# Two transformer layers, each an attention and a feed-forward block, in float32

A Trainium2 kernel in Tile, and a series of changes to it. Each change is traced through the code, then its result is given.

`layers` records every operation of all batches as an `Op` with an engine, a duration and the `Buf` objects it reads and writes; `issue` then emits them greedily by earliest start and priority. A `Buf` takes a place of its tag from `places` at its first operation and returns it when its last has been emitted, so a later user of that place stands later in program order, and semaphores are derived from that order. Batch stages run on PE, ACT, DVE and POOL, with loads on SP and, for some weights, POOL. The first call runs the weight products of `stage_ffn1` in `F32R` with activations split in two parts and sets `flag` from the low 12 bits of the gate, up and down weights; the second call repeats all work in `F32` when `flag` is positive. The checked inputs have `S` = `D` = 512 and an inner width of 1408, so `KT` and `NT` are 4 and `NI` is 11.

## The inputs

The reference program's inputs, by name, type and shape:

~~~text
L0_attn_x: float32 [8, 512, 512]
L0_ffn_factors: float32 [8, 512, 512]
L0_ffn_bias: float32 [512]
L1_attn_norm_scale: float32 [512]
L1_attn_split_scale: float32 [512]
L1_attn_Wq: float32 [512, 512]
L1_attn_Wk: float32 [128, 512]
L1_attn_Wv: float32 [128, 512]
L1_attn_Wo: float32 [512, 512]
L1_ffn_gate_w: float32 [1408, 512]
L1_ffn_up_w: float32 [1408, 512]
L1_ffn_down_w: float32 [512, 1408]
L1_ffn_gate_s: float32 [1408]
L1_ffn_up_s: float32 [1408]
L1_ffn_down_s: float32 [512]
~~~

## The kernel

This version passes the check below.

~~~python
import math
from contextlib import ExitStack
import concourse.bass as bass
import concourse.tile as tile
from concourse import mybir
from concourse._compat import with_exitstack
from concourse.bass import ts
from concourse.masks import make_identity
F32 = mybir.dt.float32
F32R = mybir.dt.float32r
I32 = mybir.dt.int32
AF = mybir.ActivationFunctionType
ALU = mybir.AluOpType
AX = mybir.AxisListType
P = 128
LOW = 0xFFF
LN_EPS = 1e-5
RMS_EPS = 1e-8
class Buf:
    __slots__ = ("tag", "n", "t", "left", "end", "writers", "readers")
    count = 0
    def __init__(self, tag):
        self.tag = tag
        self.n = Buf.count
        Buf.count += 1
        self.t = None
        self.left = 0
        self.end = 0.0
        self.writers = {}
        self.readers = {}
class Op:
    __slots__ = ("eng", "dur", "lat", "fn", "bufs", "succ", "wait", "prio", "ready", "n", "table")
class Recorder:
    LAT = {"PE": 0.25, "ACT": 0.22, "DVE": 0.12, "POOL": 0.15, "SP": 2.2}
    def __init__(self):
        self.ops = []
        self.prio = 0.0
    def add(self, eng, dur, fn, reads=(), writes=(), room=(), after=(), table=None, lat=None):
        op = Op()
        op.eng, op.dur, op.fn, op.table = eng, dur, fn, table
        op.lat = self.LAT[eng] if lat is None else lat
        op.prio = self.prio
        op.succ, op.wait, op.ready = [], 0, 0.0
        op.n = len(self.ops)
        before = set(after)
        bufs = set(room)
        for ref in reads:
            b, k = ref if isinstance(ref, tuple) else (ref, None)
            bufs.add(b)
            for part, w in b.writers.items():
                if k is None or part is None or part == k:
                    before.add(w)
            b.readers.setdefault(k, []).append(op)
        for ref in writes:
            b, k = ref if isinstance(ref, tuple) else (ref, None)
            bufs.add(b)
            for part, w in b.writers.items():
                if k is None or part is None or part == k:
                    before.add(w)
            for part, rs in b.readers.items():
                if k is None or part is None or part == k:
                    before.update(rs)
            if k is None:
                b.writers, b.readers = {None: op}, {}
            else:
                b.writers[k] = op
                b.readers[k] = []
        before.discard(op)
        op.bufs = sorted(bufs, key=lambda b: b.n)
        for b in op.bufs:
            b.left += 1
        op.wait = len(before)
        for o in sorted(before, key=lambda o: o.n):
            o.succ.append(op)
        self.ops.append(op)
        return op
    def issue(self, places, slack=0.1):
        free = {tag: [(0.0, i, t) for i, t in enumerate(ts_)] for tag, ts_ in places.items()}
        clock = dict.fromkeys(self.LAT, 0.0)
        table = None
        ready = {e: [] for e in self.LAT}
        for op in self.ops:
            if not op.wait:
                ready[op.eng].append(op)
        left = len(self.ops)
        order = []
        def start(op):
            at = max(op.ready, clock[op.eng])
            need = {}
            for b in op.bufs:
                if b.t is None:
                    need[b.tag] = need.get(b.tag, 0) + 1
            for tag, n in need.items():
                f = free[tag]
                if len(f) < n:
                    return None
                at = max(at, f[n - 1][0])
            if op.table is not None and op.table != table:
                at += 1.3
            return at
        while left:
            best = None
            for e, ops in ready.items():
                able = [(s, op.prio, op.n, op) for op in ops if (s := start(op)) is not None]
                if not able:
                    continue
                first = min(able)[0]
                pick = min((p, n, s, op) for s, p, n, op in able if s <= first + slack)
                if best is None or (pick[2], pick[1]) < best[:2]:
                    best = (pick[2], pick[1], pick[3])
            if best is None:
                stuck = sorted(
                    (op.prio, e, [b.tag for b in op.bufs if b.t is None])
                    for e, ops in ready.items()
                    for op in ops
                )
                raise RuntimeError(f"no operation can start, for want of buffers: {stuck[:12]}")
            at, _, op = best
            e = op.eng
            ready[e].remove(op)
            for b in op.bufs:
                if b.t is None:
                    _, _, b.t = free[b.tag].pop(0)
            if op.table is not None:
                table = op.table
            clock[e] = at + op.dur
            end = at + op.dur + op.lat
            op.fn()
            left -= 1
            for b in op.bufs:
                b.left -= 1
                b.end = max(b.end, end)
                if not b.left:
                    free[b.tag].append((b.end, len(order), b.t))
                    free[b.tag].sort(key=lambda x: x[:2])
            order.append(at)
            for o in op.succ:
                o.wait -= 1
                o.ready = max(o.ready, end)
                if not o.wait:
                    ready[o.eng].append(o)
        return clock
@with_exitstack
def sandwich_kernel(
    ctx: ExitStack,
    tc: tile.TileContext,
    x_in: bass.AP,
    factors: bass.AP,
    ffn_bias: bass.AP,
    norm_scale: bass.AP,
    split_scale: bass.AP,
    wq_t: bass.AP,
    wk_t: bass.AP,
    wv_t: bass.AP,
    wo_t: bass.AP,
    gate_t: bass.AP,
    up_t: bass.AP,
    down_t: bass.AP,
    gate_s: bass.AP,
    up_s: bass.AP,
    down_s: bass.AP,
    out: bass.AP,
):
    nc = tc.nc
    keep = ctx.enter_context(tc.tile_pool(name="keep", bufs=1))
    flag = keep.tile([1, 1], I32, tag="flag", name="flag")
    data = (
        x_in,
        factors,
        ffn_bias,
        norm_scale,
        split_scale,
        wq_t,
        wk_t,
        wv_t,
        wo_t,
        gate_t,
        up_t,
        down_t,
        gate_s,
        up_s,
        down_s,
        out,
    )
    layers(tc, *data, flag)
    low_bits = nc.values_load(
        flag[:, :],
        min_val=0,
        max_val=P * LOW,
        skip_runtime_bounds_check_because="it is a sum of P numbers from 0 to LOW",
    )
    with tc.If(low_bits > 0):
        layers(tc, *data, None)
@with_exitstack
def layers(
    ctx: ExitStack,
    tc: tile.TileContext,
    x_in,
    factors,
    ffn_bias,
    norm_scale,
    split_scale,
    wq_t,
    wk_t,
    wv_t,
    wo_t,
    gate_t,
    up_t,
    down_t,
    gate_s,
    up_s,
    down_s,
    out,
    flag,
):
    split = flag is not None
    nc = tc.nc
    B, S, D = x_in.shape
    R = factors.shape[0]
    INTER = gate_t.shape[1]
    DH = 64
    G = 2
    NT = S // P
    KT = D // P
    NI = INTER // P
    NPAIR = D // (G * DH)
    CUTS = [(0, 6), (6, NI)]
    pool = ctx.enter_context(tc.tile_pool(name="sb", bufs=1))
    psum = ctx.enter_context(tc.tile_pool(name="ps", bufs=1, space=bass.MemoryType.PSUM))
    def one(tag, shape, dtype=F32):
        return pool.tile(shape, dtype, tag=tag, name=tag)
    def several(tag, n, shape, dtype=F32):
        return [one(f"{tag}{i}", shape, dtype) for i in range(n)]
    FAST = F32R if split else F32
    BIG = [P, KT, D]
    places = {
        "x": several("x", 11, [P, D]),
        "big": several("big", 7, BIG),
        "kv": several("kv", 2, [P, S]),
        "e": several("e", 4, [P, S]),
        "z": several("z", 4, [P, D]),
        "row": several("row", 3, [P, D]),
        **{f"u{i}": several(f"u{i}", 1, [P, D - (i + 1) * P]) for i in range(KT - 1)},
        "rT": several("rT", 2, [P, KT, P]),
        "sig": several("sig", 2, [P, S]),
        "ws": several("ws", 4, [P, KT, P]),
        "wgu": several("wgu", 4, [P, KT, P], FAST),
        **{f"hd{c}": several(f"hd{c}", 1, [P, hi - lo, S]) for c, (lo, hi) in enumerate(CUTS)},
        "hl": several("hl", 2, BIG, FAST),
        "st": several("st", 16, [P, 6]),
        "mv": several("mv", 24, [P, 2]),
        "ve": several("ve", 24, [P, 1]),
        "rstd": several("rstd", 24, [P, 1]),
        "s1": several("s1", 24, [P, 1]),
        "f": [psum.tile([P, D], F32, tag=f"f{i}", name=f"f{i}") for i in range(5)],
        "g": [psum.tile([P, D], F32, tag=f"g{i}", name=f"g{i}") for i in range(3)],
    }
    ident = one("ident", [P, P])
    make_identity(nc, ident)
    half = one("half", [P, 1])
    nc.gpsimd.memset(half, 0.5)
    mhalf = one("mhalf", [P, 1])
    nc.gpsimd.memset(mhalf, -0.5)
    ones = one("ones", [P, 1])
    nc.gpsimd.memset(ones, 1.0)
    def flat(t):
        return t[:, :, :].rearrange("p k n -> p (k n)")
    def blocks(t):
        return t[:, :].rearrange("p (k q) -> p k q", q=P)
    rec = Recorder()
    add = rec.add
    class Fixed(Buf):
        __slots__ = ()
        def __init__(self, name, shape, dtype=F32):
            super().__init__(name)
            places[name] = [one(name, shape, dtype)]
    def load(buf, src, part=None, us=0.85, view=lambda t: t[:, :], after=()):
        def go():
            nc.sync.dma_start(view(buf.t), src)
        return add("SP", us, go, writes=[buf if part is None else (buf, part)], after=after)
    fsum = Fixed("fsum", BIG)
    bias_bc = Fixed("bias_bc", [P, D])
    ds_bc = Fixed("ds_bc", [P, D])
    ns = Fixed("ns", [P, KT])
    ss = Fixed("ss", [P, KT])
    nsss = Fixed("nsss", [P, KT])
    gs = Fixed("gs", [P, NI])
    us_ = Fixed("us", [P, NI])
    wd = Fixed("wd", [P, NI, D], FAST)
    def load_short(buf, src, us, part=None, view=lambda t: t[:, :], after=()):
        ref = buf if part is None else (buf, part)
        if split:
            add(
                "POOL",
                1.2,
                lambda: nc.gpsimd.dma_start(view(buf.t), src),
                writes=[ref],
                after=after,
                lat=3.0,
            )
        else:
            add("SP", us, lambda: nc.sync.dma_start(view(buf.t), src), writes=[ref], after=after)
    def staging():
        bufs = [Buf(f"hd{c}") for c in range(len(CUTS))]
        while True:
            for buf, (lo, hi) in zip(bufs, CUTS):
                for j in range(hi - lo):
                    yield buf, j
    def load_fixed():
        rec.prio = 0.15
        slots = staging()
        for kt in range(KT):
            rec.prio = 0.15 + 0.01 * kt
            load(fsum, factors[0, ts(kt, P), :], part=kt, view=lambda t, kt=kt: t[:, kt, :])
            for r in range(1, R):
                f, j = next(slots)
                load(f, factors[r, ts(kt, P), :], part=j, view=lambda t, j=j: t[:, j, :])
                def go(f=f, j=j, kt=kt):
                    d = fsum.t[:, kt, :]
                    nc.vector.tensor_tensor(d, d, f.t[:, j, :], ALU.add)
                add("DVE", 0.69, go, reads=[(f, j)], writes=[(fsum, kt)])
        load(bias_bc, ffn_bias.partition_broadcast(P))
        rec.prio = 0.3
        load(ns, norm_scale, us=0.45)
        load(ss, split_scale, us=0.45)
        def go():
            nc.vector.tensor_tensor(nsss.t[:, :], ns.t[:, :], ss.t[:, :], ALU.mult)
        add("DVE", 0.16, go, reads=[ns, ss], writes=[nsss])
        rec.prio = 0.95
        load(gs, gate_s, us=0.45)
        load(us_, up_s, us=0.45)
        for c in range(NI):
            load_short(wd, down_t[ts(c, P), :], 0.85, c, lambda t, c=c: t[:, c, :])
        load(ds_bc, down_s.partition_broadcast(P))
    def look_at_low_bits():
        low, most, total = Buf("z"), Buf("s1"), Buf("f")
        rec.prio = 1.0
        bits = lambda: low.t[:, :].bitcast(I32)
        add("DVE", 0.3, lambda: nc.vector.memset(bits(), 0), writes=[low])
        slots = staging()
        pieces = [(w, c) for w in (gate_t, up_t, down_t) for c in range(NI)]
        for n, (w, c) in enumerate(pieces):
            rec.prio = 1.0 + 0.01 * n
            raw, j = next(slots)
            if w is down_t:
                load(raw, w[ts(c, P), :], part=j, view=lambda t, j=j: t[:, j, :])
            else:
                load(
                    raw,
                    w[:, ts(c, P)].rearrange("(k p) n -> p k n", p=P),
                    part=j,
                    view=lambda t, j=j: blocks(t[:, j, :]),
                )
            def gather(raw=raw, j=j):
                nc.vector.tensor_tensor(
                    bits(), bits(), raw.t[:, j, :].bitcast(I32), ALU.bitwise_or
                )
            add("DVE", 0.69, gather, reads=[(raw, j)], writes=[low])
        def masked():
            nc.vector.tensor_scalar(bits(), bits(), LOW, None, ALU.bitwise_and)
            nc.vector.tensor_reduce(most.t[:, :], bits(), AX.X, ALU.max)
        add("DVE", 1.3, masked, writes=[low, most])
        def summed():
            nc.tensor.matmul(total.t[0:1, 0:1], most.t[:, :], ones, start=True, stop=True)
        add("PE", 0.2, summed, reads=[most], writes=[total])
        add("DVE", 0.16, lambda: nc.vector.tensor_copy(flag[:, :], total.t[0:1, 0:1]), reads=[total])
    def load_slice(tag, src, c, after=()):
        buf = Buf(tag)
        how = load_short if tag == "wgu" else load
        how(
            buf,
            src[:, ts(c, P)].rearrange("(k p) n -> p k n", p=P),
            us=0.9,
            view=lambda t: t[:, :, :],
            after=after,
        )
        return buf
    def ref(r):
        return r[0]
    def buf_of(r):
        return r[0][0] if isinstance(r[0], tuple) else r[0]
    def ap(r):
        return r[1](buf_of(r).t)
    def whole(b):
        return (b, lambda t: t[:, :])
    def part(b, k):
        return ((b, k), lambda t, k=k: t[:, k, :])
    def moments(src, us=0.67):
        st, mv, ve, rstd = Buf("st"), Buf("mv"), Buf("ve"), Buf("rstd")
        add(
            "DVE",
            us,
            lambda: nc.vector.bn_stats(st.t[:, :], ap(src)),
            reads=[ref(src)],
            writes=[st],
            room=[mv, ve, rstd],
        )
        add("DVE", 0.17, lambda: nc.vector.bn_aggr(mv.t[:, :], st.t[:, :]), reads=[st], writes=[mv])
        add(
            "POOL",
            0.24,
            lambda: nc.gpsimd.tensor_scalar(ve.t[:, :], mv.t[:, 1:2], LN_EPS, None, ALU.add),
            reads=[mv],
            writes=[ve],
        )
        add(
            "POOL",
            0.59,
            lambda: nc.gpsimd.tensor_tensor(rstd.t[:, :], ve.t[:, :], mhalf, ALU.pow),
            reads=[ve],
            writes=[rstd],
        )
        return mv, rstd
    def normalize(dst, src, mv, rstd, us=0.6, room=(), after=()):
        def go():
            nc.vector.tensor_scalar(
                ap(dst), ap(src), mv.t[:, 0:1], rstd.t[:, :], ALU.subtract, ALU.mult
            )
        add("DVE", us, go, reads=[ref(src), mv, rstd], writes=[ref(dst)], room=room, after=after)
    def layernorm(dst, src, us=0.6):
        mv, rstd = moments(src)
        normalize(dst, src, mv, rstd, us)
        return mv, rstd
    def add_layernorm(xt, src, us=0.6):
        y = buf_of(src) if buf_of(src).tag == "z" else Buf("z")
        layernorm(whole(y), src, us)
        add(
            "POOL",
            1.26,
            lambda: nc.gpsimd.tensor_tensor(ap(xt), ap(xt), y.t[:, :], ALU.add),
            reads=[y],
            writes=[ref(xt)],
        )
    def mm(bank, n, us, go, reads, tag="f", room=()):
        return add("PE", us, go, reads=reads, writes=[bank], room=room)
    def softmax_row(sc, e):
        nmax, tot, rtot = Buf("s1"), Buf("s1"), Buf("s1")
        add(
            "DVE",
            0.68,
            lambda: nc.vector.tensor_reduce(nmax.t[:, :], sc.t[:, :], AX.X, ALU.max, negate=True),
            reads=[sc],
            writes=[nmax],
        )
        add(
            "ACT",
            0.9,
            lambda: nc.scalar.activation(
                e.t[:, :], sc.t[:, :], AF.Exp, bias=nmax.t[:, :], accum_out=tot.t[:, :]
            ),
            reads=[sc, nmax],
            writes=[e, tot],
            table="exp",
        )
        add(
            "DVE",
            0.16,
            lambda: nc.vector.reciprocal(rtot.t[:, :], tot.t[:, :]),
            reads=[tot],
            writes=[rtot],
        )
        add(
            "DVE",
            0.48,
            lambda: nc.vector.tensor_scalar(e.t[:, :], e.t[:, :], rtot.t[:, :], None, ALU.mult),
            reads=[rtot],
            writes=[e],
        )
    def transpose_to(dst, src, copy="ACT", room=()):
        pt = Buf("f")
        def go():
            for c in range(KT):
                nc.tensor.transpose(blocks(pt.t)[:, c, :], ap(src)[:, ts(c, P)], ident)
        add("PE", 0.54, go, reads=[ref(src)], writes=[pt], room=[buf_of(dst), *room])
        if copy == "ACT":
            add("ACT", 0.58, lambda: nc.scalar.copy(ap(dst), blocks(pt.t)), reads=[pt], writes=[ref(dst)])
        elif copy == "DVE":
            add(
                "DVE",
                0.69,
                lambda: nc.vector.tensor_copy(ap(dst), blocks(pt.t)),
                reads=[pt],
                writes=[ref(dst)],
            )
        return pt
    def column(b, t):
        return ((b, t), lambda tt, t=t: tt[:, :, ts(t, P)])
    def stage_attn0(x, at):
        xn, xnT, wT = Buf("big"), Buf("big"), Buf("big")
        rec.prio = at
        for t in range(NT):
            mv, rstd = moments(whole(x[t]))
            normalize(part(xn, t), whole(x[t]), mv, rstd, room=[xnT, wT])
            transpose_to(column(xnT, t), part(xn, t))
        upper = []
        for i in range(KT):
            rec.prio = at + 0.02 * (i + 1)
            e = Buf("e")
            sc = Buf("f")
            def gram(i=i, sc=sc):
                for j in range(i):
                    nc.tensor.transpose(sc.t[:, ts(j, P)], upper[j].t[:, ts(i - j - 1, P)], ident)
                for t in range(NT):
                    nc.tensor.matmul(
                        sc.t[:, i * P :],
                        xn.t[:, t, ts(i, P)],
                        xn.t[:, t, i * P :],
                        start=(t == 0),
                        stop=(t == NT - 1),
                    )
            u = Buf(f"u{i}") if i + 1 < KT else None
            mm(sc, 4, 3.45 - 0.75 * i, gram, [xn, *upper], room=[e, u] if u else [e])
            if u is not None:
                add(
                    "ACT",
                    0.5 - 0.1 * i,
                    lambda i=i, u=u, sc=sc: nc.scalar.copy(
                        u.t[:, :], sc.t[:, (i + 1) * P :]
                    ),
                    reads=[sc],
                    writes=[u],
                )
                upper.append(u)
            softmax_row(sc, e)
            transpose_to(column(wT, i), whole(e))
        for t in range(NT):
            rec.prio = at + 0.1 + 0.02 * t
            po = Buf("f")
            def context(t=t, po=po):
                for j in range(KT):
                    nc.tensor.matmul(
                        po.t[:, :],
                        xnT.t[:, j, ts(t, P)],
                        wT.t[:, j, :],
                        start=(j == 0),
                        stop=(j == KT - 1),
                    )
            mm(po, 4, 3.45, context, [(xnT, t), wT])
            add_layernorm(whole(x[t]), whole(po), 0.8)
    def stage_ffn0(x, at):
        for t in range(NT):
            rec.prio = at + 0.02 * t
            xn = Buf("row")
            layernorm(whole(xn), whole(x[t]))
            xnT = Buf("rT")
            transpose_to((xnT, lambda tt: tt[:, :, :]), whole(xn))
            po = Buf("f")
            def mixed(po=po, xnT=xnT):
                for kt in range(KT):
                    nc.tensor.matmul(
                        po.t[:, :],
                        xnT.t[:, kt, :],
                        fsum.t[:, kt, :],
                        start=(kt == 0),
                        stop=(kt == KT - 1),
                    )
            mm(po, 4, 3.45, mixed, [xnT, fsum])
            z = Buf("z")
            add(
                "DVE",
                0.69,
                lambda po=po, z=z: nc.vector.scalar_tensor_tensor(
                    z.t[:, :], po.t[:, :], 1.0 / math.sqrt(R), bias_bc.t[:, :], ALU.mult, ALU.add
                ),
                reads=[po, bias_bc],
                writes=[z],
            )
            add_layernorm(whole(x[t]), whole(z))
    def stage_attn1(x, at):
        hT, qT = Buf("big"), Buf("big")
        stats = []
        first = None
        for t in range(NT):
            rec.prio = at + 0.02 * t
            xn, h = Buf("row"), Buf("row")
            mv, rstd = Buf("mvl"), Buf("rstdl")
            st, ve = Buf("st"), Buf("ve")
            src = whole(x[t])
            add(
                "DVE",
                0.67,
                lambda st=st, src=src: nc.vector.bn_stats(st.t[:, :], ap(src)),
                reads=[ref(src)],
                writes=[st],
            )
            o = add(
                "DVE",
                0.17,
                lambda st=st, mv=mv: nc.vector.bn_aggr(mv.t[:, :], st.t[:, :]),
                reads=[st],
                writes=[mv],
            )
            first = first or o
            add(
                "POOL",
                0.24,
                lambda mv=mv, ve=ve: nc.gpsimd.tensor_scalar(
                    ve.t[:, :], mv.t[:, 1:2], LN_EPS, None, ALU.add
                ),
                reads=[mv],
                writes=[ve],
            )
            add(
                "POOL",
                0.59,
                lambda ve=ve, rstd=rstd: nc.gpsimd.tensor_tensor(
                    rstd.t[:, :], ve.t[:, :], mhalf, ALU.pow
                ),
                reads=[ve],
                writes=[rstd],
            )
            normalize(whole(xn), src, mv, rstd, room=[h])
            stats.append((mv, rstd))
            ssq, nrm, den, rden = Buf("s1"), Buf("s1"), Buf("s1"), Buf("s1")
            add(
                "ACT",
                0.85,
                lambda h=h, xn=xn, ssq=ssq: nc.scalar.activation(
                    h.t[:, :], xn.t[:, :], AF.Square, accum_out=ssq.t[:, :]
                ),
                reads=[xn],
                writes=[h, ssq],
            )
            add(
                "POOL",
                0.58,
                lambda nrm=nrm, ssq=ssq: nc.gpsimd.tensor_tensor(
                    nrm.t[:, :], ssq.t[:, :], half, ALU.pow
                ),
                reads=[ssq],
                writes=[nrm],
            )
            add(
                "DVE",
                0.16,
                lambda den=den, nrm=nrm: nc.vector.tensor_scalar(
                    den.t[:, :], nrm.t[:, :], D**-0.5, RMS_EPS, ALU.mult, ALU.add
                ),
                reads=[nrm],
                writes=[den],
            )
            add(
                "DVE",
                0.16,
                lambda den=den, rden=rden: nc.vector.reciprocal(rden.t[:, :], den.t[:, :]),
                reads=[den],
                writes=[rden],
            )
            add(
                "DVE",
                0.49,
                lambda h=h, xn=xn, rden=rden: nc.vector.tensor_scalar(
                    h.t[:, :], xn.t[:, :], rden.t[:, :], None, ALU.mult
                ),
                reads=[xn, rden],
                writes=[h],
            )
            pt = transpose_to(column(hT, t), whole(h), copy=None, room=[qT])
            def scaled(t=t, pt=pt):
                for kt in range(KT):
                    nc.scalar.mul(
                        hT.t[:, kt, ts(t, P)], blocks(pt.t)[:, kt, :], nsss.t[:, kt : kt + 1]
                    )
            add("ACT", 1.25, scaled, reads=[pt, nsss], writes=[(hT, t)])
        rec.prio = at + 0.08
        wk = load_slice("ws", wk_t, 0, after=[first])
        wv = load_slice("ws", wv_t, 0, after=[first])
        kT, v = Buf("kv"), Buf("kv")
        pk = Buf("f")
        def keys():
            for kt in range(KT):
                nc.tensor.matmul(
                    pk.t[:, :], wk.t[:, kt, :], hT.t[:, kt, :], start=(kt == 0), stop=(kt == KT - 1)
                )
        mm(pk, 4, 3.45, keys, [wk, hT])
        add("ACT", 0.58, lambda: nc.scalar.copy(kT.t[:, :], pk.t[:, :]), reads=[pk], writes=[kT])
        pv = Buf("f")
        def values():
            for t in range(NT):
                for kt in range(KT):
                    nc.tensor.matmul(
                        blocks(pv.t)[:, t, :],
                        hT.t[:, kt, ts(t, P)],
                        wv.t[:, kt, :],
                        start=(kt == 0),
                        stop=(kt == KT - 1),
                    )
        mm(pv, 16, 3.8, values, [wv, hT])
        add("ACT", 0.58, lambda: nc.scalar.copy(v.t[:, :], pv.t[:, :]), reads=[pv], writes=[v])
        for i in range(NPAIR):
            rec.prio = at + 0.09 + 0.05 * i
            wq = load_slice("ws", wq_t, i, after=[first])
            pq = Buf("f")
            def queries(wq=wq, pq=pq):
                for kt in range(KT):
                    nc.tensor.matmul(
                        pq.t[:, :],
                        wq.t[:, kt, :],
                        hT.t[:, kt, :],
                        start=(kt == 0),
                        stop=(kt == KT - 1),
                    )
            asked = mm(pq, 4, 3.45, queries, [wq, hT], room=[qT])
            add(
                "ACT",
                0.6,
                lambda i=i, pq=pq: nc.scalar.mul(qT.t[:, i, :], pq.t[:, :], DH**-0.5),
                reads=[pq],
                writes=[(qT, i)],
            )
        wos = []
        for i in range(NPAIR):
            aT = [Buf("big") for _ in range(G)]
            for s in range(NT):
                rec.prio = at + 0.1 + 0.05 * i + 0.01 * s
                es = [Buf("e") for _ in range(G)]
                scs = [Buf("f") for _ in range(G)]
                def scores(i=i, s=s, scs=scs):
                    for g in range(G):
                        gp = ts(g, DH)
                        nc.tensor.matmul(
                            scs[g].t[:, :],
                            qT.t[gp, i, ts(s, P)],
                            kT.t[gp, :],
                            start=True,
                            stop=True,
                        )
                add("PE", 1.15, scores, reads=[(qT, i), kT], writes=scs, room=[*es, *aT])
                for g in range(G):
                    softmax_row(scs[g], es[g])
                    transpose_to(column(aT[g], s), whole(es[g]), copy=("ACT", "DVE")[g])
            rec.prio = at + 0.1 + 0.05 * i + 0.045
            po = Buf("f")
            def values_of(aT=aT, po=po):
                for t in range(NT):
                    for g in range(G):
                        gp = ts(g, DH)
                        nc.tensor.matmul(
                            po.t[gp, :],
                            v.t[:, t * P + g * DH : t * P + (g + 1) * DH],
                            aT[g].t[:, t, :],
                            start=(t == 0),
                            stop=(t == NT - 1),
                        )
            attended = mm(po, 8, 4.0, values_of, [*aT, v])
            wos.append(Buf("ws"))
            load(wos[i], wo_t[ts(i, P), :], view=flat, after=[asked])
            add(
                "ACT",
                0.58,
                lambda i=i, po=po: nc.scalar.copy(qT.t[:, i, :], po.t[:, :]),
                reads=[po],
                writes=[(qT, i)],
            )
        for t in range(NT):
            rec.prio = at + 0.32 + 0.01 * t
            po = Buf("f")
            def projected(t=t, po=po):
                for i in range(NPAIR):
                    nc.tensor.matmul(
                        po.t[:, :],
                        qT.t[:, i, ts(t, P)],
                        flat(wos[i].t),
                        start=(i == 0),
                        stop=(i == NPAIR - 1),
                    )
            mm(po, 4, 3.45, projected, [qT, *wos])
            xn = Buf("row")
            normalize(whole(xn), whole(x[t]), *stats[t], after=[attended])
            z = Buf("z")
            last = add(
                "DVE",
                0.69,
                lambda po=po, z=z, xn=xn: nc.vector.tensor_tensor(
                    z.t[:, :], po.t[:, :], xn.t[:, :], ALU.add
                ),
                reads=[po, xn],
                writes=[z],
            )
            add_layernorm(whole(x[t]), whole(z))
        return last
    def in_parts(dsts, src, reads, us):
        lead = dsts[0]
        add(
            "ACT",
            us,
            lambda: nc.scalar.copy(ap(lead), src()),
            reads=reads,
            writes=[ref(lead)],
        )
        if split:
            rest = dsts[1]
            add(
                "DVE",
                us + 0.1,
                lambda: nc.vector.tensor_tensor(
                    ap(rest), src(), ap(lead).bitcast(F32), ALU.subtract
                ),
                reads=[*reads, ref(lead)],
                writes=[ref(rest)],
            )
    def stage_ffn1(x, b, at, after):
        PASS = 0.215 if split else 0.86
        xs = [Buf("hl") for _ in range(1 + split)]
        for t in range(NT):
            rec.prio = at + 0.01 * t
            xn = Buf("row")
            mv, rstd = moments(whole(x[t]))
            normalize(whole(xn), whole(x[t]), mv, rstd, room=xs)
            pt = transpose_to(column(xs[0], t), whole(xn), copy=None, room=xs)
            in_parts([column(d, t) for d in xs], lambda pt=pt: blocks(pt.t), [pt], 0.6)
        hds = [Buf(f"hd{c}") for c in range(len(CUTS))]
        for c, (lo, hi) in enumerate(CUTS):
            for it in range(lo, hi):
                rec.prio = at + 0.05 + 0.02 * it
                sig = Buf("sig")
                hd = part(hds[c], it - lo)
                pg, pu = Buf("g"), Buf("g")
                wg = load_slice("wgu", gate_t, it, after=[after])
                wu = load_slice("wgu", up_t, it, after=[after])
                def product(bank, w):
                    def go():
                        n = 0
                        for kt in range(KT):
                            for d in xs:
                                nc.tensor.matmul(
                                    bank.t[:, :],
                                    w.t[:, kt, :],
                                    d.t[:, kt, :],
                                    start=(n == 0),
                                    stop=(n == KT * len(xs) - 1),
                                )
                                n += 1
                    return go
                us = PASS * KT * len(xs)
                mm(pg, 4, us, product(pg, wg), [wg, *xs], room=[hds[c]])
                mm(pu, 4, us, product(pu, wu), [wu, *xs])
                gsc = lambda it=it: gs.t[:, it : it + 1]
                usc = lambda it=it: us_.t[:, it : it + 1]
                add(
                    "ACT",
                    0.69,
                    lambda sig=sig, pg=pg, gsc=gsc: nc.scalar.activation(
                        sig.t[:, :], pg.t[:, :], AF.Sigmoid, scale=gsc()
                    ),
                    reads=[pg, gs],
                    writes=[sig],
                    table="sig",
                )
                add(
                    "DVE",
                    0.75,
                    lambda sig=sig, pg=pg, gsc=gsc: nc.vector.scalar_tensor_tensor(
                        sig.t[:, :], pg.t[:, :], gsc(), sig.t[:, :], ALU.mult, ALU.mult
                    ),
                    reads=[pg, gs],
                    writes=[sig],
                )
                add(
                    "DVE",
                    0.75,
                    lambda sig=sig, pu=pu, usc=usc, hd=hd: nc.vector.scalar_tensor_tensor(
                        ap(hd), pu.t[:, :], usc(), sig.t[:, :], ALU.mult, ALU.mult
                    ),
                    reads=[pu, us_, sig],
                    writes=[ref(hd)],
                )
        for t in range(NT):
            po = Buf("g")
            for c, (lo, hi) in enumerate(CUTS):
                rec.prio = at + 0.3 + 0.02 * t + 0.01 * c
                n = hi - lo
                if split:
                    hl = Buf("hl")
                    half_of = lambda k, hl=hl, n=n: (
                        (hl, k),
                        lambda tt, k=k, n=n: flat(tt)[:, k * KT * D // 2 :][
                            :, : n * P
                        ].rearrange("p (i q) -> p i q", q=P),
                    )
                    src = lambda c=c, t=t: hds[c].t[:, :, ts(t, P)]
                    in_parts([half_of(0), half_of(1)], src, [hds[c]], 0.85)
                    ops = [half_of(0), half_of(1)]
                else:
                    ops = [(hds[c], lambda tt, t=t: tt[:, :, ts(t, P)])]
                def down(ops=ops, po=po, lo=lo, hi=hi):
                    for it in range(lo, hi):
                        for k, o in enumerate(ops):
                            nc.tensor.matmul(
                                po.t[:, :],
                                ap(o)[:, it - lo, :],
                                wd.t[:, it, :],
                                start=(it == 0 and k == 0),
                                stop=(it == NI - 1 and k == len(ops) - 1),
                            )
                mm(po, n, PASS * n * len(ops), down, [*{buf_of(o): 0 for o in ops}, wd])
            z = Buf("z")
            add(
                "DVE",
                0.69,
                lambda po=po, z=z: nc.vector.tensor_tensor(
                    z.t[:, :], po.t[:, :], ds_bc.t[:, :], ALU.mult
                ),
                reads=[po, ds_bc],
                writes=[z],
            )
            add_layernorm(whole(x[t]), whole(z))
            add(
                "SP",
                0.85,
                lambda t=t: nc.sync.dma_start(out[b, ts(t, P), :], x[t].t[:, :]),
                reads=[x[t]],
            )
    places["mvl"] = several("mvl", 2 * NT, [P, 2])
    places["rstdl"] = several("rstdl", 2 * NT, [P, 1])
    for b in range(B):
        x = [Buf("x") for _ in range(NT)]
        rec.prio = b - 0.2
        for t in range(NT):
            load(x[t], x_in[b, ts(t, P), :])
        if b == 0:
            load_fixed()
            if split:
                look_at_low_bits()
        stage_attn0(x, b + 0.0)
        stage_ffn0(x, b + 0.3)
        last = stage_attn1(x, b + 0.6)
        stage_ffn1(x, b, b + FILL, last)
    rec.issue(places)
FILL = 1.8
def kernel(**inputs):
    import numpy as np
    import concourse.bacc as bacc
    from concourse.bass_utils import run_bass_kernel_spmd
    a = {k: np.asarray(v) for k, v in inputs.items()}
    D, H, DH = 512, 8, 64
    order = [c for i in range(H // 2) for h in (i, i + H // 2) for c in range(h * DH, (h + 1) * DH)]
    def columns(v):
        return v.reshape(-1, P).T
    laid = {
        "x": a["L0_attn_x"],
        "factors": a["L0_ffn_factors"],
        "ffn_bias": a["L0_ffn_bias"],
        "norm_scale": columns(a["L1_attn_norm_scale"]),
        "split_scale": columns(a["L1_attn_split_scale"]),
        "wq_t": a["L1_attn_Wq"][order, :].T,
        "wk_t": a["L1_attn_Wk"].T,
        "wv_t": a["L1_attn_Wv"].T,
        "wo_t": a["L1_attn_Wo"][:, order].T,
        "gate_t": a["L1_ffn_gate_w"].T,
        "up_t": a["L1_ffn_up_w"].T,
        "down_t": a["L1_ffn_down_w"].T,
        "gate_s": columns(a["L1_ffn_gate_s"]),
        "up_s": columns(a["L1_ffn_up_s"]),
        "down_s": a["L1_ffn_down_s"],
    }
    nc = bacc.Bacc("TRN2", target_bir_lowering=False, num_devices=1)
    arrays, args = {}, []
    for name, v in laid.items():
        v = np.ascontiguousarray(v)
        arrays[f"in_{name}"] = v
        args.append(
            nc.dram_tensor(f"in_{name}", v.shape, mybir.dt.from_np(v.dtype), kind="ExternalInput").ap()
        )
    shape = laid["x"].shape
    args.append(nc.dram_tensor("out_0", shape, F32, kind="ExternalOutput").ap())
    with tile.TileContext(nc) as tc:
        sandwich_kernel(tc, *args)
    r = run_bass_kernel_spmd(nc, [arrays], core_ids=[0])
    return r.results[0]["out_0"]
~~~

## The check

Each version is built for the chip and then run in the instruction-level simulator with its race detector on. The run must end, and the outputs must be finite and agree with the reference within bounds. A version can fail by a data race (a PSUM bank conflict among them), a semaphore race, a deadlock, NaN or inf, wrong values, a read of memory that it has not written, or a refusal by the build. The simulator fills memory that was never written with NaN and refuses most reads of bytes that still belong to an earlier tile. Tile gives a tile its slot at its first write; tiles of one tag take their slots in the order in which the code first writes them, while other ready work may be reordered; a deadlock over slots is found when the kernel is built.

## Change 1, to the kernel above

This one passes the check and is taken as given; some later changes start from it.

~~~diff
--- before.py
+++ after.py
@@ -231,14 +231,17 @@
         return pool.tile(shape, dtype, tag=tag, name=tag)
     def several(tag, n, shape, dtype=F32):
         return [one(f"{tag}{i}", shape, dtype) for i in range(n)]
+    def columns(tag, n, width):
+        t = one(tag, [P, n * width])
+        return [t[:, ts(i, width)] for i in range(n)]
     FAST = F32R if split else F32
     BIG = [P, KT, D]
     places = {
-        "x": several("x", 11, [P, D]),
-        "big": several("big", 7, BIG),
+        "x": several("x", 9, [P, D]),
+        "big": several("big", 8, BIG),
         "kv": several("kv", 2, [P, S]),
         "e": several("e", 4, [P, S]),
-        "z": several("z", 4, [P, D]),
+        "z": several("z", 3, [P, D]),
         "row": several("row", 3, [P, D]),
         **{f"u{i}": several(f"u{i}", 1, [P, D - (i + 1) * P]) for i in range(KT - 1)},
         "rT": several("rT", 2, [P, KT, P]),
@@ -247,11 +250,11 @@
         "wgu": several("wgu", 4, [P, KT, P], FAST),
         **{f"hd{c}": several(f"hd{c}", 1, [P, hi - lo, S]) for c, (lo, hi) in enumerate(CUTS)},
         "hl": several("hl", 2, BIG, FAST),
-        "st": several("st", 16, [P, 6]),
-        "mv": several("mv", 24, [P, 2]),
-        "ve": several("ve", 24, [P, 1]),
-        "rstd": several("rstd", 24, [P, 1]),
-        "s1": several("s1", 24, [P, 1]),
+        "st": columns("st", 16, 6),
+        "mv": columns("mv", 24, 2),
+        "ve": columns("ve", 24, 1),
+        "rstd": columns("rstd", 24, 1),
+        "s1": columns("s1", 24, 1),
         "f": [psum.tile([P, D], F32, tag=f"f{i}", name=f"f{i}") for i in range(5)],
         "g": [psum.tile([P, D], F32, tag=f"g{i}", name=f"g{i}") for i in range(3)],
     }
@@ -911,8 +914,8 @@
                 lambda t=t: nc.sync.dma_start(out[b, ts(t, P), :], x[t].t[:, :]),
                 reads=[x[t]],
             )
-    places["mvl"] = several("mvl", 2 * NT, [P, 2])
-    places["rstdl"] = several("rstdl", 2 * NT, [P, 1])
+    places["mvl"] = columns("mvl", 2 * NT, 2)
+    places["rstdl"] = columns("rstdl", 2 * NT, 1)
     for b in range(B):
         x = [Buf("x") for _ in range(NT)]
         rec.prio = b - 0.2
~~~

## Change 2, on top of change 1

~~~diff
--- before.py
+++ after.py
@@ -237,11 +237,11 @@
     FAST = F32R if split else F32
     BIG = [P, KT, D]
     places = {
-        "x": several("x", 9, [P, D]),
-        "big": several("big", 8, BIG),
+        "x": several("x", 11, [P, D]),
+        "big": several("big", 7, BIG),
         "kv": several("kv", 2, [P, S]),
         "e": several("e", 4, [P, S]),
-        "z": several("z", 3, [P, D]),
+        "z": several("z", 4, [P, D]),
         "row": several("row", 3, [P, D]),
         **{f"u{i}": several(f"u{i}", 1, [P, D - (i + 1) * P]) for i in range(KT - 1)},
         "rT": several("rT", 2, [P, KT, P]),
~~~

The change sets `x` to eleven buffers, `big` to seven and `z` to four, and leaves the statistics as column slices and `FILL` at 1.8. Two things are to be checked: whether `issue` can start an operation at every step with seven `big` buffers shared by `stage_attn0` and `stage_attn1`, and whether column slices reused by several engines keep each write behind the earlier reads.

`issue` reads the length of each list in `places`, the durations, `op.prio` and `op.n`; it hands `b.t` on without looking at it. `stage_attn0` takes three `big` at its first `normalize` through `room=[xnT, wT]` and asks for no more; `stage_attn1` takes `hT` and `qT`, then two `aT` at `scores`. With 11, 7 and 4 places, 24, 16 and 8 columns, and `FILL = 1.8`, every input to `issue` equals that of the kernel printed above, which is given as passing. Each step therefore picks the same operation, and none is without a candidate.

`columns` cuts one tile into slices `t[:, ts(i, width)]`. A slice returns to `free` only when `b.left` reaches zero, after the last reader's `op.fn()`, so the next write of that column is emitted behind every earlier read. The access history of the tile turns that order into waits across DVE, POOL, ACT and PE. Waits point only to earlier instructions, so sharing a tile closes no circle. Each `Buf`'s first access is a write, as `room` only reserves, so no unwritten column is read.

Verdict: it passes the check.

Result: the version passed the check.

## Change 3, to the kernel above

~~~diff
--- before.py
+++ after.py
@@ -234,11 +234,11 @@
     FAST = F32R if split else F32
     BIG = [P, KT, D]
     places = {
-        "x": several("x", 11, [P, D]),
-        "big": several("big", 7, BIG),
+        "x": several("x", 9, [P, D]),
+        "big": several("big", 8, BIG),
         "kv": several("kv", 2, [P, S]),
         "e": several("e", 4, [P, S]),
-        "z": several("z", 4, [P, D]),
+        "z": several("z", 3, [P, D]),
         "row": several("row", 3, [P, D]),
         **{f"u{i}": several(f"u{i}", 1, [P, D - (i + 1) * P]) for i in range(KT - 1)},
         "rT": several("rT", 2, [P, KT, P]),
~~~

The change sets `x` to nine buffers, `big` to eight and `z` to three, and leaves every small statistic in a tile of its own. Two things are to be checked: whether `issue` always finds an operation that can start with nine `x` and three `z` buffers, and whether the whole pool, with each small tile's padding, fits in an SBUF partition.

All loads of `x` are ready from the first step and need only an `x` place, so `issue` hands places out by `prio`, in batch order. Nine places hold two whole batches and one tile, and the oldest unfinished batch has its four. A `z` goes back after the POOL addition in `add_layernorm`, or after `masked` for `low`, and asks for no second `z`. Its `mv`, `ve` and `rstd` compete with at most nine `x`, three `z` and five `f` sources, 17 of 24 places. Neither count blocks by itself.

In KiB a partition, `x` takes 18, `big` 64 and `z` 6, together 88 where the kernel above has 86. The other tags down to `hl` take 83, and `fsum`, `wd`, `bias_bc` and `ds_bc` take 34, which makes 205. `ident` and the eight small constants add 0.8125. The 128 statistics tiles, padded to 32 bytes each, add 4.

The sum is about 209.8. The Trainium skill's page "SBUF — State Buffer" counts about 208 KiB usable on a partition, so the pool has no room in either call.

Verdict: the build refuses it.

Result: the version was refused by the build.

~~~text
ValueError: Not enough space for pool "sb" with 209.8125 kb per partition, max_allocated=0 in MemoryType.SB. There was 207.8125 kb per partition left
  Pool allocated at kernel.py:228
  line 968, in kernel: sandwich_kernel(tc, *args)
~~~

## Change 4, on top of change 1

~~~diff
--- before.py
+++ after.py
@@ -250,11 +250,11 @@
         "wgu": several("wgu", 4, [P, KT, P], FAST),
         **{f"hd{c}": several(f"hd{c}", 1, [P, hi - lo, S]) for c, (lo, hi) in enumerate(CUTS)},
         "hl": several("hl", 2, BIG, FAST),
-        "st": columns("st", 16, 6),
-        "mv": columns("mv", 24, 2),
-        "ve": columns("ve", 24, 1),
-        "rstd": columns("rstd", 24, 1),
-        "s1": columns("s1", 24, 1),
+        "st": several("st", 16, [P, 6]),
+        "mv": several("mv", 24, [P, 2]),
+        "ve": several("ve", 24, [P, 1]),
+        "rstd": several("rstd", 24, [P, 1]),
+        "s1": several("s1", 24, [P, 1]),
         "f": [psum.tile([P, D], F32, tag=f"f{i}", name=f"f{i}") for i in range(5)],
         "g": [psum.tile([P, D], F32, tag=f"g{i}", name=f"g{i}") for i in range(3)],
     }
~~~

The change gives each `st`, `mv`, `ve`, `rstd` and `s1` buffer its own tile again, while `mvl` and `rstdl` remain column slices and `big` remains at eight. Two things are to be checked: whether the padded small tiles fit in an SBUF partition beside the other tags, and whether `normalize` receives valid operands from both whole tiles and column slices.

The lists for `st`, `mv`, `ve`, `rstd` and `s1` hold 16 + 24 × 4 = 112 tiles. Each is 4 to 24 bytes wide and is padded to 32, which makes 3584 bytes, 3.5 KiB a partition; as five column tiles they took 384 + 192 + 3 × 96 = 864 bytes. `mvl` and `rstdl` stay at 64 and 32 bytes.

The rest, in KiB: nine `x`, eight `big` and three `z` take 18 + 64 + 6 = 88, the other tags down to `hl` 83, and `fsum`, `wd`, `bias_bc` and `ds_bc` 34, together 205. `ident` and eight small constants add 0.8125. With 3.5 and 0.09 the pool needs about 209.4. A partition has 224 less 16 of DMA scratch, about 208, so the pool is more than 1 KiB too large.

`normalize` takes `mv.t[:, 0:1]` and `rstd.t[:, :]`. From a `[P, 2]` tile or a two-column slice the first is `[P, 1]`, and the second is one column in both forms, all starting on four-byte boundaries. The operands are valid; the space alone stops the build.

Verdict: the build refuses it.

Result: the version was refused by the build.

~~~text
ValueError: Not enough space for pool "sb" with 209.40625 kb per partition, max_allocated=0 in MemoryType.SB. There was 207.8125 kb per partition left
  Pool allocated at kernel.py:228
  line 971, in kernel: sandwich_kernel(tc, *args)
~~~

## Change 5, on top of change 1

~~~diff
--- before.py
+++ after.py
@@ -914,8 +914,8 @@
                 lambda t=t: nc.sync.dma_start(out[b, ts(t, P), :], x[t].t[:, :]),
                 reads=[x[t]],
             )
-    places["mvl"] = columns("mvl", 2 * NT, 2)
-    places["rstdl"] = columns("rstdl", 2 * NT, 1)
+    places["mvl"] = several("mvl", 2 * NT, [P, 2])
+    places["rstdl"] = several("rstdl", 2 * NT, [P, 1])
     for b in range(B):
         x = [Buf("x") for _ in range(NT)]
         rec.prio = b - 0.2
~~~

The change gives each `mvl` and `rstdl` buffer its own tile again, while the other five small tags remain column slices. Two things are to be checked: whether each `mvl` and `rstdl` value survives until the second `normalize` in `stage_attn1` has read it, and whether the sixteen separate tiles with their padding fit in an SBUF partition beside eight `big` buffers.

In `stage_attn1` a `Buf("mvl")` is named by four operations: `bn_aggr` writes it, the POOL addition reads it, and two `normalize` calls read it. A `Buf("rstdl")` is named by the POOL power that writes it and by both calls. `issue` returns a place only when `b.left` is zero, so after the call with `*stats[t], after=[attended]`. A new `bn_aggr` or POOL power into that tile is emitted behind this reader, and the tile's access history makes it wait across engines. Both lists still hold `2 * NT` = 8 places, so `issue` chooses exactly as in the version it starts from.

Sixteen tiles padded to 32 bytes take 512 bytes, against 64 + 32 for the slices. In KiB, `x`, `big` and `z` take 18 + 64 + 6 = 88, the other tags down to `hl` 83, and `fsum`, `wd`, `bias_bc` and `ds_bc` 34. `ident` and the small constants add 0.8125, the five column tiles 0.84375, these sixteen 0.5. The sum is 207.15625, below the 207.8125 that the kernel above occupies, so it fits.

Verdict: it passes the check.

Result: the version passed the check.

## Change 6, to the kernel above

~~~diff
--- before.py
+++ after.py
@@ -300,20 +300,17 @@
             )
         else:
             add("SP", us, lambda: nc.sync.dma_start(view(buf.t), src), writes=[ref], after=after)
-    def staging():
-        bufs = [Buf(f"hd{c}") for c in range(len(CUTS))]
-        while True:
-            for buf, (lo, hi) in zip(bufs, CUTS):
-                for j in range(hi - lo):
-                    yield buf, j
     def load_fixed():
         rec.prio = 0.15
-        slots = staging()
+        staged = [Buf(f"hd{c}") for c in range(len(CUTS))]
+        slots = [(staged[c], j) for c, (lo, hi) in enumerate(CUTS) for j in range(hi - lo)]
+        n = 0
         for kt in range(KT):
             rec.prio = 0.15 + 0.01 * kt
             load(fsum, factors[0, ts(kt, P), :], part=kt, view=lambda t, kt=kt: t[:, kt, :])
             for r in range(1, R):
-                f, j = next(slots)
+                f, j = slots[n % len(slots)]
+                n += 1
                 load(f, factors[r, ts(kt, P), :], part=j, view=lambda t, j=j: t[:, j, :])
                 def go(f=f, j=j, kt=kt):
                     d = fsum.t[:, kt, :]
@@ -337,28 +334,22 @@
         rec.prio = 1.0
         bits = lambda: low.t[:, :].bitcast(I32)
         add("DVE", 0.3, lambda: nc.vector.memset(bits(), 0), writes=[low])
-        slots = staging()
         pieces = [(w, c) for w in (gate_t, up_t, down_t) for c in range(NI)]
         for n, (w, c) in enumerate(pieces):
             rec.prio = 1.0 + 0.01 * n
-            raw, j = next(slots)
             if w is down_t:
-                load(raw, w[ts(c, P), :], part=j, view=lambda t, j=j: t[:, j, :])
+                raw = Buf("ws")
+                load(raw, w[ts(c, P), :], view=flat)
             else:
-                load(
-                    raw,
-                    w[:, ts(c, P)].rearrange("(k p) n -> p k n", p=P),
-                    part=j,
-                    view=lambda t, j=j: blocks(t[:, j, :]),
+                raw = load_slice("ws", w, c)
+            def gather(raw=raw):
+                nc.vector.tensor_tensor(
+                    bits(), bits(), flat(raw.t).bitcast(I32), ALU.bitwise_or
                 )
-            def gather(raw=raw, j=j):
-                nc.vector.tensor_tensor(
-                    bits(), bits(), raw.t[:, j, :].bitcast(I32), ALU.bitwise_or
-                )
-            add("DVE", 0.69, gather, reads=[(raw, j)], writes=[low])
+            add("DVE", 0.69, gather, reads=[raw], writes=[low])
         def masked():
-            nc.vector.tensor_scalar(bits(), bits(), LOW, None, ALU.bitwise_and)
-            nc.vector.tensor_reduce(most.t[:, :], bits(), AX.X, ALU.max)
+            nc.vector.tensor_scalar(low.t[:, :], low.t[:, :], LOW, None, ALU.bitwise_and)
+            nc.vector.tensor_reduce(most.t[:, :], low.t[:, :], AX.X, ALU.max)
         add("DVE", 1.3, masked, writes=[low, most])
         def summed():
             nc.tensor.matmul(total.t[0:1, 0:1], most.t[:, :], ones, start=True, stop=True)
~~~

The change removes `staging`, cycles `load_fixed` through a list of `hd` slots, loads the pieces of `look_at_low_bits` into `ws` buffers, and passes `low.t` without the `I32` bitcast in `masked`. Two things are to be checked: whether `issue` can always start an operation with four shared `ws` buffers, and whether `masked` leaves in `most` numbers that make `flag` positive whenever a low bit is set.

Each of the 33 pieces gets a `Buf("ws")`; their loads are ready from the first step and are taken by rising `prio`. A `gather` waits for its own load and, through `writes=[low]`, for the gather in front, then returns its place. The oldest piece never waits for a second `ws`, so the pieces close no circle among the four places and lead on to `masked`.

`low` is `Buf("z")`, and the `z` tiles have the default dtype `F32`. `memset` and `gather` reach it through `bits()`, bitcast to `I32`. The new `tensor_scalar` takes `low.t[:, :]` as input and output with `ALU.bitwise_and`. A bitwise operation needs an integer element type, which is why the replaced lines went through `bits()`, so the `F32` view is refused. `issue` calls `op.fn()` while building, and the build stops at this first line of `masked`.

The `tensor_reduce` behind it holds a second fault: patterns 0 to 4095 read as fp32 are zero or subnormals under 1e-41, and their sum copied to `flag` becomes 0. That concerns values at execution, so the refused instruction is met first.

Verdict: the build refuses it.

Result: the version was refused by the build.

~~~text
AssertionError: tensor_scalar: the bit-vector op pair op0=bitwise_and, op1=bypass needs an integer dtype (int8/16/32 or uint8/16/32), got dt.float32 (the ISA's integer datapath dtype set, which the compiler back end checks at codegen)
  line 185, in sandwich_kernel: layers(tc, *data, flag)
  line 920, in layers: rec.issue(places)
  line 128, in issue: op.fn()
  line 351, in masked: nc.vector.tensor_scalar(low.t[:, :], low.t[:, :], LOW, None, ALU.bitwise_and)
~~~
